# Swin transformer block: layer norms, shifted-window attention and MLP with residuals

A Trainium2 kernel in raw Bass, and a series of changes to it. Each change is traced through the code, then its result is given.

The kernel handles 8 images of 16 windows, and most queues run a loop over p that covers 64 window pairs, the tensor queue working 4 pairs ahead on the first scores. For each pair the tensor queue computes query-major scores (`scores_s1`) for the row maxima, key-major scores (`scores_s2`) for the exponentials, and the products with the values (`weighted_values`). The vector queue takes maxima and norms, the scalar queue copies projections and applies Exp and Gelu, the gpsimd queue shares the norm work, and the sync queue moves split query and key parts and maxima into `q_rows` and `k_rows`. PSUM tiles such as `Q0`, `Q1`, `ps1`, `ps2`, `pav` and `pch` are reused many times, and counting semaphores (`mT_done`, `mmid_done`, `s2_done`, `va_done` and others) order every hand-over between queues.

## The inputs

The reference program's inputs, by name, type and shape:

~~~text
x: float32 [8, 16, 128, 32]
L0_conv_g1: float32 [32]
L0_conv_b1: float32 [32]
L0_conv_qkv_w: float32 [32, 96]
L0_conv_qkv_b: float32 [96]
L0_conv_rpb: float32 [441, 4]
L0_conv_proj_w: float32 [32, 32]
L0_conv_proj_b: float32 [32]
L0_conv_g2: float32 [32]
L0_conv_b2: float32 [32]
L0_conv_fc1_w: float32 [32, 128]
L0_conv_fc1_b: float32 [128]
L0_conv_fc2_w: float32 [128, 32]
L0_conv_fc2_b: float32 [32]
~~~

## The kernel

This version passes the check below. Parts that the changes do not touch are left out, as marked.

~~~python
from contextlib import ExitStack
import concourse.bass as bass
from concourse import mybir
B, H, W, C = 8, 16, 128, 32
HEADS, HD = 4, 8
WH, WW, SHIFT = 4, 32, 2
TOK = WH * WW
GW = W // WW
NG = H // WH
WPI = GW * NG
F = 4 * C
IMG = WPI * C
SCALE = HD ** -0.5
EPS = 1e-5
SLOT_PARTS = ((0, 0, 0, 1, 2, 1), (2, 1, 0, 0, 0, 1))
HIGH, MID, LOW = 0, 1, 2
AUX = 6
NBUF = 3
ROW = GW * 2 * NG * TOK
PAIRS = B * WPI // 2
PPI = WPI // 2
GROUPS = PAIRS // 2
OCTETS = PAIRS // 4
LEAD = 4
AV_LAG = 2
NPROB = 4
_WIDTHS = dict(g1=1, b1=1, qkb=1, qks=1, colscale=128, wqk=128, ident=128, id3=32,
# ... lines 28 to 32 left out
NPCOL = _at
PSPLIT = PCOL["g2"][0]
def swin_kernel(nc, x, params, rel_i_in, rel_j_in, aux_in, scratch, rel_scratch, out):
    fp32, bf16 = mybir.dt.float32, mybir.dt.bfloat16
    ALU, ACT, AX = mybir.AluOpType, mybir.ActivationFunctionType, mybir.AxisListType
    with ExitStack() as ctx:
        def sb(name, shape, dt=fp32):
            return ctx.enter_context(nc.sbuf_tensor(name, shape, dt))
        def sem(name):
            return ctx.enter_context(nc.semaphore(name))
        def two(name):
            return [sem(name + "0"), sem(name + "1")]
        X = sb("X", [128, B * IMG])
        par = sb("par", [128, NPCOL])
        def P(name):
            lo, hi = PCOL[name]
            return par[:, lo:hi]
# ... lines 50 to 94 left out
        def psum(name, cols):
            return ctx.enter_context(nc.psum_tensor(name, [128, cols], fp32))
# ... lines 97 to 100 left out
        def first_home(j):
            return ps2 if j in (1, 3) else ps1
        def mlp_home(m, lo):
            return (pav, pch)[m % 2] if m < B - 1 else (Q1 if lo else Q0)
# ... lines 105 to 138 left out
        def after(eng, s, count):
            if count > 0:
                eng.wait_ge(s, count)
        def first_norm(n):
            return (1, 0) if n == 1 else (0, max(n - 1, 0))
        def second_norm(m):
            return 1, m + 1
        def img(b):
            return X[:, b * IMG:(b + 1) * IMG]
        def per_window(t):
            return t.rearrange("p (n c) -> p n c", c=C)
        def slot(n, i):
            return i if n == 0 else 1 - i
        def low_parts(n, i):
            return 2 * n + i if n else 1
        def gather_first(eng, part, qk):
            eng.wait_ge(d_scr[part], 16)
            eng.wait_ge((zero_q, zero_k)[qk][0], 1)
            for s in range(6):
                if SLOT_PARTS[qk][s] == part:
                    dst = (q_rows, k_rows)[qk][s:128:8, 0, :].rearrange("p (a n) -> p a n", n=512)
                    src = scratch[0, part].rearrange("u a k e n -> k e (u a) n")[qk]
                    eng.dma_start(dst[:, 4:8], src[:, 4:8]).then_inc(d_first, 16)
        def window_rows(P_, hh, wi):
            at = ((P_ % PPI // 2 * 2 + hh) * NG + 2 * (P_ % 2) + wi) * TOK
            return slice(at, at + TOK)
        def gathered(n):
            return 16 * (13 * (n // NBUF) + (12 if n % NBUF else 0))
        def gather(eng, n, part, qk):
            eng.wait_ge(d_scr[part], 16 * (n + 1))
            if n >= NBUF:
                eng.wait_ge(s2_done, PPI * (n - NBUF + 1))
            else:
                eng.wait_ge((zero_q, zero_k)[qk][n], 1)
            for s in range(6):
                if SLOT_PARTS[qk][s] == part:
                    dst = (q_rows, k_rows)[qk][s:128:8, n % NBUF, :].rearrange("p (a n) -> p a n", n=512)
                    src = scratch[n % 2, part].rearrange("u a k e n -> k e (u a) n")[qk]
                    eng.dma_start(dst, src).then_inc(d_qk[n % NBUF], 16)
        FIRST = -LEAD
        @block.sync
        def _(sp):
            sp.dma_start(img(0), x[:, 0:IMG]).then_inc(d_x[0], 16)
            sp.dma_start(img(1), x[:, IMG:2 * IMG]).then_inc(d_x[1], 16)
            sp.dma_start(par[:, PSPLIT:], params[:, PSPLIT:]).then_inc(d_par[1], 16)
            sp.dma_start(prob[:, 2, 0:512], rel_j_in).then_inc(d_relraw, 16)
            sp.dma_start(img(2), x[:, 2 * IMG:3 * IMG]).then_inc(d_x[2], 16)
            sp.dma_start(prob[:, 0, 0:512], rel_i_in).then_inc(d_reli, 16)
            sp.dma_start(aux_first[:].bitcast(fp32),
                         aux_in.rearrange("k j n -> (k j) n")[:, 0:ROW // 4].rearrange("r (a n) -> a r n", n=256)) \
                .then_inc(d_aux_first, 16)
            def aux_rows(i):
                lo = 0 if i else ROW // 2
                sp.wait_ge(zero_q[i], 1)
                sp.dma_start(q_rows[AUX:128:8, i, lo:].bitcast(fp32), aux_in[0, :, lo // 2:]).then_inc(d_aux[i], 16)
                sp.wait_ge(zero_k[i], 1)
                sp.dma_start(k_rows[AUX:128:8, i, lo:].bitcast(fp32), aux_in[1, :, lo // 2:]).then_inc(d_aux[i], 16)
            for i in range(2):
                aux_rows(i)
# ... lines 198 to 201 left out
            def scatter(n, part):
                if n > 2:
                    sp.wait_ge(d_qk[(n - 2) % NBUF], gathered(n - 2))
                if n == 2:
                    sp.wait_ge(d_first, 192)
                sp.wait_ge((hi_done, mid_done, lo_done)[part], low_parts(n, 1) if part == LOW else 2 * n + 2)
                sp.dma_start(scratch[n % 2, part].rearrange("u a k e n -> (a k e) u n"),
                             parts[:, n % 2, part, :, :]).then_inc(d_scr[part], 16)
            def clear_max(n):
                sp.wait_ge(s2_done, PPI * (n - NBUF + 1))
                dst = q_rows[AUX:128:32, n % NBUF, :].bitcast(fp32)
                sp.dma_start(dst, aux_in[0, 0:1, :].to_broadcast([4, ROW // 2])).then_inc(d_qk[n % NBUF], 16)
            def send_max(k):
                b, wx = k // GW, k % GW
                for at, t, done in ((AUX, m_hi, mhi_done), (AUX + 32, m_mid, mmid_done)):
                    sp.wait_ge(done, k + 1)
                    sp.dma_start(q_rows[at:128:64, b % NBUF, wx * 1024:(wx + 1) * 1024],
                                 t[:, k % 2, :]).then_inc(d_m[k % 2], 16)
            def scatter_first(part):
                sp.wait_ge((hi_done, mid_done, lo_done)[part], low_parts(0, 1) if part == LOW else 2)
                sp.dma_start(scratch[0, part, 1].rearrange("a k e n -> (a k e) n"),
                             parts[:, 0, part, 1, :]).then_inc(d_scr[part], 16)
            scatter_first(HIGH)
            sp.wait_ge(d_relscr, 48)
            sp.dma_start(rel_j[0:96].rearrange("p c e h n -> p (c e h n)"),
                         rel_scratch.rearrange("a j c n -> (a j) (c n)")).then_inc(d_relj, 16)
            scatter_first(MID)
            gather_first(sp, HIGH, 0)
            scatter_first(LOW)
            gather_first(sp, HIGH, 1)
            gather_first(sp, LOW, 0)
            gather_first(sp, LOW, 1)
            for p in range(FIRST, PAIRS):
                b, s = p // PPI, p % PPI
                n = b + 2
                if p % 2 == 0 and 0 <= (p + 2) // 2 < GROUPS:
                    send_max((p + 2) // 2)
                if s == 0 and 2 <= b + 1 < B:
                    gather(sp, b + 1, LOW, 0)
                    gather(sp, b + 1, LOW, 1)
                if p == -2:
                    scatter(1, HIGH)
                    scatter(1, MID)
                    gather(sp, 1, HIGH, 0)
                if p == 0:
                    scatter(1, LOW)
                    gather(sp, 1, HIGH, 1)
                    gather(sp, 1, MID, 0)
                    gather(sp, 1, LOW, 0)
# ... lines 251 to 272 left out
            for half in range(2):
                sp.wait_ge(res_done, B + half)
                sp.dma_start(out[:, (B - 1) * IMG + 256 * half:(B - 1) * IMG + 256 * (half + 1)],
                             res[:, 1, 256 * half:256 * (half + 1)]).then_inc(d_out[1], 16)
            sp.wait_ge(d_out[0], 16 * (B // 2))
            sp.wait_ge(d_out[1], 16 * (B // 2 + 1))
        @block.gpsimd
        def _(pool):
            pool.memset(sel[:].rearrange("p k s n -> p (k s n)").bitcast(fp32), 0.0).then_inc(sel_zero, 1)
            pool.memset(q_rows[:, 0, ROW // 2:].bitcast(fp32), 0.0).then_inc(zero_q[0], 1)
            pool.memset(neghalf[:], -0.5).then_inc(half_ready, 1)
            def values_home(i):
                pool.memset(va[:, i], 0.0).then_inc(va_ready, 1)
                pool.wait_ge(va_ready, 2 * i + 1)
                pool.memset(va[:, i, 16:].rearrange("p (n c) -> p n c", c=32)[:, :, HD:HD + 1],
                            1.0).then_inc(va_ready, 1)
# ... lines 289 to 300 left out
            def mean_of(t):
                i, seq = t
                pool.wait_ge(sum_done[i], seq + 1)
                after(pool, xc_done[i], seq)
                pool.tensor_scalar(mean[:, i, :], ssum[:, i, :], 1.0 / C, None, ALU.mult).then_inc(mean_done[i], 1)
            def variance_of(t):
                i, seq = t
                pool.wait_ge(vsum_done[i], seq + 1)
                after(pool, rstd_done[i], seq)
                pool.tensor_scalar(var[:, i, :], vsum[:, i, :], 1.0 / C, EPS, ALU.mult, ALU.add).then_inc(var_done[i], 1)
# ... lines 311 to 317 left out
            def power(t):
                i, seq = t
                pool.wait_ge(var_done[i], seq + 1)
                after(pool, yn_done[i], seq)
                pool.tensor_tensor(rstd[:, i, :], var[:, i, :], neghalf[:], ALU.pow).then_inc(rstd_done[i], 1)
            def scale(t):
                i, seq = t
                pool.wait_ge(rstd_done[i], seq + 1)
                pool.wait_ge(xc_done[i], seq + 1)
                if i == 1 and seq:
                    after(pool, yT2_done, seq - 1)
                else:
                    after(pool, yTp_done[i], seq)
                pool.tensor_tensor(per_window(yn[:, i, :]), per_window(xc[:, i, :]),
                                   rstd[:, i, :].unsqueeze(2).to_broadcast([128, WPI, C]),
                                   ALU.mult).then_inc(yn_done[i], 1)
            def low_part(n, i):
                pool.wait_ge(mid_done, 2 * n + i + 1)
                after(pool, d_scr[LOW], 16 * (n - 1))
                u = slot(n, i)
                pool.tensor_tensor(parts[:, n % 2, LOW, u, :], rest[:, u, :], parts[:, n % 2, MID, u, :],
                                   ALU.subtract).then_inc(lo_done, 1)
            def square(t):
                i, seq = t
                pool.wait_ge(xc_done[i], seq + 1)
                pool.wait_ge(vsum_done[i], seq)
                pool.tensor_tensor(sq[:, i, :], xc[:, i, :], xc[:, i, :], ALU.mult).then_inc(sq_done[i], 1)
            def add_proj_bias(b):
                pool.wait_ge(pb_ready, 1)
                pool.wait_ge(xc_done[first_norm(b)[0]], first_norm(b)[1] + 1)
                pool.tensor_tensor(per_window(img(b)), per_window(img(b)),
                                   pb[:].unsqueeze(1).to_broadcast([128, WPI, C]), ALU.add).then_inc(xpb_done, 1)
            def add_mlp_bias(m):
                pool.wait_ge(xc_done[1], m + 2)
                pool.tensor_tensor(per_window(img(m)), per_window(img(m)),
                                   P("fc2b").unsqueeze(1).to_broadcast([128, WPI, C]), ALU.add).then_inc(xmb_done, 1)
# ... lines 354 to 399 left out
        def _(dve):
            dve.memset(zero[:], 0.0).then_inc(zero_ready, 1)
            dve.memset(k_rows[:, 0, ROW // 2:].bitcast(fp32), 0.0).then_inc(zero_k[0], 1)
            def sums(t, n):
                i, seq = t
                after(dve, xc_done[i], seq)
                dve.tensor_reduce(ssum[:, i, :], per_window(img(n)), AX.X, ALU.add).then_inc(sum_done[i], 1)
            def means(t, n):
                i, seq = t
                sums(t, n)
                dve.wait_ge(sum_done[i], seq + 1)
                dve.tensor_scalar(mean[:, i, :], ssum[:, i, :], 1.0 / C, None, ALU.mult).then_inc(mean_done[i], 1)
            def square_sums(t):
                i, seq = t
                dve.wait_ge(sq_done[i], seq + 1)
                after(dve, rstd_done[i], seq)
                dve.tensor_reduce(vsum[:, i, :], per_window(sq[:, i, :]), AX.X, ALU.add).then_inc(vsum_done[i], 1)
            def variances(t):
                i, seq = t
                square_sums(t)
                dve.wait_ge(vsum_done[i], seq + 1)
                dve.tensor_scalar(var[:, i, :], vsum[:, i, :], 1.0 / C, EPS, ALU.mult, ALU.add).then_inc(var_done[i], 1)
# ... lines 422 to 428 left out
            def scale(t):
                i, seq = t
                if i == 1 and seq:
                    after(dve, yT2_done, seq - 1)
                dve.wait_ge(rstd_done[i], seq + 1)
                dve.tensor_tensor(per_window(yn[:, i, :]), per_window(xc[:, i, :]),
                                  rstd[:, i, :].unsqueeze(2).to_broadcast([128, WPI, C]),
                                  ALU.mult).then_inc(yn_done[i], 1)
# ... lines 437 to 445 left out
            def row_max(j):
                k = j // 2
                if j % 2 == 0:
                    after(dve, mT_done, k - 1)
                dve.wait_ge(s1_done, j + 1)
                dst = negm[:, k % 2].rearrange("p (a g) -> p a g", g=NG)[:, :, 2 * (j % 2):2 * (j % 2) + 2]
                dve.tensor_reduce(dst, first_home(j)[:].rearrange("p (a u n) -> p a u n", u=2, n=TOK), AX.X, ALU.max,
                                  negate=True).then_inc(max_done, 1)
            def middle_max(k):
                dve.wait_ge(mhi_done, k + 1)
                after(dve, d_m[k % 2], 32 * (k // 2))
                dve.tensor_tensor(m_mid[:, k % 2, :], Q1[0:16, 0:TOK], m_hi[:, k % 2, :],
                                  ALU.subtract).then_inc(mmid_done, 1)
            def normalize(q):
# ... lines 460 to 464 left out
                dve.tensor_tensor(onorm[:].rearrange("p (n d) -> p n d", d=HD), o[:, :, 0:HD],
                                  rec[:].unsqueeze(2).to_broadcast([128, 32, HD]), ALU.mult).then_inc(on_done, 1)
            def add_attention(q):
                dve.wait_ge(proj_done, q + 1)
# ... lines 469 to 472 left out
            def mlp_tokens(m, lo=0, hi=512):
                dve.wait_ge(fc2_done, m + 1 + lo // 256)
                after(dve, res_done, m)
                dve.transpose(m_tok[:, lo:hi], mlp_home(m, lo)[:, lo:hi]).then_inc(mtok_done, 1)
            def add_residual(m, lo=0, hi=512):
                dve.wait_ge(mtok_done, m + 1 + lo // 256)
                dve.wait_ge(xmb_done, m + 1)
                after(dve, d_out[m % 2], 16 * (m // 2))
                dve.tensor_tensor(res[:, m % 2, lo:hi], m_tok[:, lo:hi], img(m)[:, lo:hi], ALU.add).then_inc(res_done, 1)
            def channels_second(m):
                i, seq = second_norm(m)
                dve.wait_ge(yn_done[i], seq + 1)
                dve.transpose(yT2[:, m, :], yn[:, i, :]).then_inc(yT2_done, 1)
            def square(t):
                i, seq = t
                dve.wait_ge(xc_done[i], seq + 1)
                after(dve, vsum_done[i], seq)
                dve.tensor_tensor(sq[:, i, :], xc[:, i, :], xc[:, i, :], ALU.mult).then_inc(sq_done[i], 1)
# ... lines 491 to 493 left out
            dve.wait_ge(d_par[0], 16)
            dve.tensor_tensor(wqk_c[:], P("wqk"), P("colscale"), ALU.mult).then_inc(w_ready, 1)
            dve.wait_ge(w_ready, 1)
            dve.tensor_scalar(wqk[:], wqk_c[:], P("g1"), None, ALU.mult).then_inc(w_ready, 1)
            variances(first_norm(0))
            dve.wait_ge(d_x[1], 16)
# ... lines 500 to 509 left out
            dve.tensor_copy(b1wide[:], P("b1").to_broadcast([128, 128])).then_inc(w_ready, 1)
            dve.tensor_scalar(wv[:], P("wv"), P("g1"), None, ALU.mult).then_inc(w_ready, 1)
            dve.tensor_scalar(w1[:], P("w1"), P("g2"), None, ALU.mult).then_inc(w_ready, 1)
            dve.wait_ge(d_x[2], 16)
            means(first_norm(2), 2)
# ... lines 515 to 520 left out
            dve.wait_ge(b_ps, 2)
            dve.tensor_scalar(v_bias[:], Q0[:, 0:128], P("vb"), None, ALU.add).then_inc(b_ready, 1)
            dve.wait_ge(mid_done, 1)
            dve.wait_ge(rest_done, 1)
            dve.tensor_tensor(parts[:, 0, LOW, 0, :], rest[:, 0, :], parts[:, 0, MID, 0, :], ALU.subtract) \
                .then_inc(lo_first, 1)
            dve.tensor_tensor(f_bias[:], Q0[:, 128:129], P("fc1b"), ALU.add).then_inc(b_ready, 1)
            dve.wait_ge(pb_ps, 1)
            dve.tensor_tensor(pb[:], Q0[:, 256:256 + C], P("pb"), ALU.add).then_inc(pb_ready, 1)
            dve.wait_ge(sel_done, 1)
            dve.tensor_copy(k_rows[:, 0, 0:1024], ps2[:]).then_inc(k_first, 1)
            dve.wait_ge(sel_done, 2)
            dve.tensor_copy(k_rows[:, 0, 1024:1536], pch[:]).then_inc(k_first, 1)
            row_max(0)
            row_max(1)
# ... lines 536 to 541 left out
            def copy_oT(q):
                dve.wait_ge(av_done, 4 * q + 4)
                dve.wait_ge(otok_done, q)
                dve.tensor_copy(oT[:], pav[:]).then_inc(oT_done, 1)
            def copy_onT(q):
                dve.wait_ge(onTp_done, q + 1)
                dve.wait_ge(proj_done, q)
                dve.tensor_copy(onT[:], pch[:, 0:256]).then_inc(onT_done, 1)
            for p in range(PAIRS):
# ... lines 551 to 560 left out
                    remainder(n, s // 2, (Q1, Q0)[s // 2])
                if s == 6 and 0 <= b - 2 < B - 2:
                    channels_second(b - 2)
                if s == 4 and 0 <= b - 1 < B - 2:
                    dve.wait_ge(x2_done, 2 * b)
                    sums(second_norm(b - 1), b - 1)
                if s == 5 and 3 <= b + 3 < B:
                    square_sums(first_norm(b + 3))
                if s == 7 and 0 <= b - 1 < B - 2:
                    square_sums(second_norm(b - 1))
                if s == 7 and b == B - 1:
                    scale(second_norm(b - 1))
                if p % 2 == 0 and 0 <= (p + 2) // 2 < GROUPS:
                    middle_max((p + 2) // 2)
                if 0 <= p < PAIRS - LEAD:
                    row_max(p + LEAD)
                if s == 4 and b == B - 1:
                    dve.wait_ge(x2_done, 2 * b)
                    means(second_norm(b - 1), b - 1)
                    center(second_norm(b - 1), b - 1)
                    square(second_norm(b - 1))
                    variances(second_norm(b - 1))
            add_attention(OCTETS - 2)
            channels_second(B - 2)
            copy_oT(OCTETS - 1)
            normalize(OCTETS - 1)
# ... lines 587 to 605 left out
            for half in range(2):
                lo, hi = 256 * half, 256 * (half + 1)
                dve.wait_ge(fc2_done, B + half)
                dve.transpose(res[:, (B - 1) % 2, lo:hi], mlp_home(B - 1, lo)[:, lo:hi]).then_inc(res_done, 1)
        @block.scalar
        def _(act):
            def square(t):
                i, seq = t
                act.wait_ge(xc_done[i], seq + 1)
                after(act, vsum_done[i], seq)
                act.activation(sq[:, i, :], xc[:, i, :], ACT.Square).then_inc(sq_done[i], 1)
            def copy_yT(n, src):
                i, seq = first_norm(n)
                act.wait_ge(yTp_done[i], seq + 1)
                after(act, vp_done, n - 1)
                act.activation(yT[:, n % 2, :], src, ACT.Copy).then_inc(yT_done, 1)
            def high_part(n, i, src):
                act.wait_ge(qk_done, n + 1)
                after(act, d_scr[HIGH], 16 * (n - 1))
                act.activation(parts[:, n % 2, HIGH, slot(n, i), :], src, ACT.Identity,
                               bias=qk_bias[:]).then_inc(hi_done, 1)
            def middle_part(n, i):
                act.wait_ge(rest_done, 2 * n + i + 1)
                after(act, d_scr[MID], 16 * (n - 1))
                act.activation(parts[:, n % 2, MID, slot(n, i), :], rest[:, slot(n, i), :], ACT.Copy).then_inc(mid_done, 1)
            def values(n):
                act.wait_ge(vp_done, n + 1)
                after(act, av_done, PPI * (n - 1))
                act.activation(va[:, n % 2, 16:].rearrange("p (n c) -> p n c", c=32)[:, :, 0:HD],
                               Q0.rearrange("p (n c) -> p n c", c=HD), ACT.Copy).then_inc(va_done, 1)
            def high_max(k):
                act.wait_ge(mT_done, k + 1)
                after(act, d_m[k % 2], 32 * (k // 2))
                act.activation(m_hi[:, k % 2, :], Q1[0:16, 0:TOK], ACT.Copy).then_inc(mhi_done, 1)
            def exponential(j):
                act.wait_ge(s2_done, j + 1)
                after(act, av_done, j - NPROB + 1)
                act.activation(prob[:, j % NPROB, :], ps2[:], ACT.Exp).then_inc(exp_done, 1)
            def gelu(m, half):
                act.wait_ge(fc1_done, 2 * m + half + 1)
                after(act, fc2_done, m - 1)
                act.activation(hT[m % 2][:, 1024 * half:1024 * (half + 1)], FC1[(2 * m + half) % 3][:], ACT.Gelu,
                               bias=f_bias[:]).then_inc(gelu_done, 1)
            act.dma_start(par[:, 0:PSPLIT], params[:, 0:PSPLIT]).then_inc(d_par[0], 16)
            act.wait_ge(zero_ready, 1)
            act.activation(k_rows[:, 1, :].bitcast(fp32), zero[:].to_broadcast([128, ROW // 2]),
                           ACT.Copy).then_inc(zero_k[1], 1)
            act.activation(q_rows[:, 1, :].bitcast(fp32), zero[:].to_broadcast([128, ROW // 2]),
                           ACT.Copy).then_inc(zero_q[1], 1)
            square(first_norm(0))
            act.wait_ge(d_par[0], 16)
            act.activation(ident_b[:], P("ident"), ACT.Copy).then_inc(ident_ready, 1)
            square(first_norm(1))
            act.wait_ge(d_par[1], 16)
            act.activation(id3_b[:], P("id3"), ACT.Copy).then_inc(ident_ready, 1)
            act.wait_ge(d_relraw, 16)
            act.activation(rel_parts[:, HIGH, :], rel_raw, ACT.Copy).then_inc(relj_hi, 1)
            copy_yT(0, Q0)
            act.wait_ge(relj_rest, 1)
            act.activation(rel_parts[:, MID, :], rel_rest, ACT.Copy).then_inc(relj_mid, 1)
            act.wait_ge(d_reli, 16)
            act.activation(rel_i[:].rearrange("p e h n -> p (e h n)"), prob[:, 0, 0:512],
                           ACT.Copy).then_inc(reli_ready, 1)
            act.wait_ge(b_ready, 1)
            high_part(0, 0, pch[:])
# ... lines 671 to 674 left out
            act.wait_ge(sel_done, 1)
            act.activation(q_rows[:, 0, 0:1024], ps1[:], ACT.Copy).then_inc(q_first, 1)
            act.wait_ge(sel_done, 2)
            act.activation(k_rows[:, 0, 1536:2048], pav[:], ACT.Copy).then_inc(k_last, 1)
            act.activation(q_rows[:, 0, 1024:2048], pq[:], ACT.Copy).then_inc(q_first, 1)
            square(first_norm(2))
            gather_first(act, MID, 0)
            gather_first(act, MID, 1)
            for p in range(FIRST, PAIRS):
# ... lines 684 to 692 left out
                if p % 4 == 3 and 0 <= (p - 7) // 4 < OCTETS:
                    q = (p - 7) // 4
                    act.wait_ge(onTp_done, q + 1)
                    after(act, proj_done, q)
                    act.activation(onT[:], pch[:, 0:256], ACT.Copy).then_inc(onT_done, 1)
                if s == 5 and 1 <= b + 1 < B:
                    if b == 0:
                        act.wait_ge(va_ready, 4)
                    values(b + 1)
                if p % 4 == 1 and 0 <= (p - 5) // 4 < OCTETS:
                    q = (p - 5) // 4
                    act.wait_ge(av_done, 4 * q + 4)
                    after(act, otok_done, q)
                    act.activation(oT[:], pav[:], ACT.Copy).then_inc(oT_done, 1)
                if p % 2 == 0 and 0 <= (p + 2) // 2 < GROUPS:
                    high_max((p + 2) // 2)
                if 0 <= p < PAIRS:
                    exponential(p)
                if p == 0:
                    gather(act, 1, MID, 1)
                if p >= 0 and n < B and s in (1, 3):
                    middle_part(n, s // 2)
                if p == -1:
                    act.wait_ge(va_ready, 2)
                    values(0)
                    high_part(1, 0, pav[:])
                    high_part(1, 1, pch[:])
                    middle_part(1, 0)
# ... lines 721 to 730 left out
            for lo in (0, 256):
                dst = hT[(B - 1) % 2][:, 1024:2048].rearrange("p (w n) -> p w n", n=512)[:, :, lo:lo + 256]
                src = FC1[(2 * B - 1) % 3][:].rearrange("p (w n) -> p w n", n=512)[:, :, lo:lo + 256]
                act.activation(dst, src, ACT.Gelu, bias=f_bias[:]).then_inc(gelu_done, 1)
        @block.tensor
        def _(pe):
            def transpose_first(n, dst):
                i, seq = first_norm(n)
                pe.wait_ge(yn_done[i], seq + 1)
                for g in range(NG):
                    mm = pe.transpose(dst[:, 128 * g:128 * (g + 1)], yn[:, i, 128 * g:128 * (g + 1)], P("ident"))
                mm.then_inc(yTp_done[i], 1)
            def project_qk(n, banks):
                pe.wait_ge(yT_done, n + 1)
                for u in range(2):
                    mm = pe.matmul(banks[u], wqk[64 * u:64 * (u + 1), :], yT[64 * u:64 * (u + 1), n % 2, :],
                                   start=True, stop=True)
                mm.then_inc(qk_done, 1)
            def project_v(n):
                for g in range(NG):
                    mm = pe.matmul(Q0[:, 128 * g:128 * (g + 1)], yT[:, n % 2, 128 * g:128 * (g + 1)], wv[:],
                                   start=True, stop=True)
                mm.then_inc(vp_done, 1)
            def transpose_max(k):
                pe.wait_ge(max_done, 2 * k + 2)
                if k:
                    pe.wait_ge(mmid_done, k)
                if k % 4 == 2 and 2 <= (k + 2) // 4 + 1 < B:
                    pe.wait_ge(rest_done, 2 * ((k + 2) // 4 + 1) + 1)
                else:
                    pe.wait_ge(yT_done, 2)
                pe.transpose(Q1[0:16, 0:TOK], negm[:, k % 2, :], P("ident")).then_inc(mT_done, 1)
            def bias_s1(j):
                home = first_home(j)
                if j < 2:
                    pe.wait_ge(q_first, 1)
                    pe.wait_ge(k_first, 1)
                elif j < LEAD:
                    after(pe, max_done, j - 1)
                else:
                    pe.wait_ge(max_done, j)
                for c in range(2):
                    for e in range(2):
                        pe.matmul(home[64 * c:64 * (c + 1), 512 * e:512 * (e + 1)],
                                  ident_b[64 * e:64 * (e + 1), 64 * e:64 * (e + 1)],
                                  rel_i[64 * e:64 * (e + 1), c].unsqueeze(2).to_broadcast([64, 2, 2, TOK]),
                                  start=True, stop=False)
            def scores_s1(j):
                b, home = j // PPI, first_home(j)
                if j == 2:
                    pe.wait_ge(q_first, 2)
                    pe.wait_ge(k_first, 2)
                    pe.wait_ge(k_last, 1)
                if j == 4:
                    pe.wait_ge(d_first, 192)
                if j == (0 if b else 4) + PPI * b and b < NBUF:
                    pe.wait_ge(d_aux[b], 32)
                if j % PPI == 0 and b:
                    pe.wait_ge(d_qk[b % NBUF], gathered(b))
                for hh in range(2):
                    for wi in range(2):
                        rows = window_rows(j, hh, wi)
                        at = 256 * hh + 128 * wi
                        for e in range(2):
                            mm = pe.matmul(home[:, 512 * e + at:512 * e + at + TOK],
                                           q_rows[64 * e:64 * e + 64, b % NBUF, rows],
                                           k_rows[64 * e:64 * e + 64, b % NBUF, rows],
                                           start=False, stop=hh == 1 and wi == 1)
                mm.then_inc(s1_done, 1)
            def bias_s2(j):
                if j == 0:
                    pe.wait_ge(max_done, LEAD)
                    pe.wait_ge(d_relj, 16)
                    pe.wait_ge(ident_ready, 2)
                after(pe, exp_done, j)
                for e in range(2):
                    for c in range(GW):
                        pe.matmul(ps2[32 * c:32 * (c + 1), 512 * e:512 * (e + 1)], id3_b[0:96, :],
                                  rel_j[0:96, c, e].unsqueeze(2).to_broadcast([96, 2, 2, TOK]),
                                  start=True, stop=False)
            def scores_s2(j):
                b, k = j // PPI, j // 2
                if j % 2 == 0:
                    pe.wait_ge(d_m[k % 2], 32 * (k // 2 + 1))
                for hh in range(2):
                    for wi in range(2):
                        rows = window_rows(j, hh, wi)
                        at = 256 * hh + 128 * wi
                        for e in range(2):
                            mm = pe.matmul(ps2[:, 512 * e + at:512 * e + at + TOK],
                                           k_rows[64 * e:64 * e + 64, b % NBUF, rows],
                                           q_rows[64 * e:64 * e + 64, b % NBUF, rows],
                                           start=False, stop=hh == 1 and wi == 1)
                mm.then_inc(s2_done, 1)
            def weighted_values(j):
                b = j // PPI
                if j % PPI == 0:
                    pe.wait_ge(va_done, b + 1)
                if j % 4 == 0:
                    after(pe, oT_done, j // 4)
                if j == 0:
                    pe.wait_ge(rest_done, 4)
                pe.wait_ge(exp_done, j + 1)
                for wi in range(2):
                    g, wx = 2 * (j % 2) + wi, j % PPI // 2
                    for h in range(HEADS):
                        at = 16 * (1 - wi) + ((g * GW + wx) * HEADS + h) * 32
                        src = (h % 2) * 512 + (h // 2) * 256 + wi * 128
                        mm = pe.matmul(pav[32 * h:32 * (h + 1), 128 * (j % 4):128 * (j % 4 + 1)],
                                       va[:, b % 2, at:at + 32], prob[:, j % NPROB, src:src + 128],
                                       start=wi == 0, stop=wi == 1)
                mm.then_inc(av_done, 1)
            def fc1(m):
                pe.wait_ge(yT2_done, m + 1)
                if m == 0:
                    pe.wait_ge(max_done, PAIRS)
                    pe.wait_ge(mmid_done, GROUPS)
                    pe.wait_ge(va_done, B)
                else:
                    pe.wait_ge(gelu_done, 2 * m - 1)
                if m == 1:
                    pe.wait_ge(exp_done, PAIRS)
                for wx in range(GW):
                    bank = FC1[(2 * m + wx // 2) % 3][:, 512 * (wx % 2):512 * (wx % 2 + 1)]
                    mm = pe.matmul(bank, w1[32 * wx:32 * (wx + 1), :], yT2[32 * wx:32 * (wx + 1), m, :], start=True,
                                   stop=True)
                    if wx % 2 == 1:
                        mm.then_inc(fc1_done, 1)
            def fc2_last():
                pe.wait_ge(xT_done, 1)
                for lo in (0, 256):
                    pe.matmul(mlp_home(B - 1, lo)[:, lo:lo + 256], P("ident"), xT[:, lo:lo + 256], start=True, stop=False)
                for half in range(2):
                    lo, hi = 256 * half, 256 * (half + 1)
                    pe.wait_ge(gelu_done, 2 * B + half)
                    for wx in range(GW):
                        mm = pe.matmul(mlp_home(B - 1, lo)[32 * wx:32 * (wx + 1), lo:hi], P("w2"),
                                       hT[(B - 1) % 2][:, 512 * wx + lo:512 * wx + hi], start=False, stop=True)
                    mm.then_inc(fc2_done, 1)
            def fc2(m):
                pe.wait_ge(gelu_done, 2 * m + (2 if m < B - 1 else 0))
                if m == 0:
                    pe.wait_ge(oT_done, OCTETS)
# ... lines 874 to 880 left out
                for lo, hi in parts_of:
                    for wx in range(GW):
                        mm = pe.matmul(mlp_home(m, lo)[32 * wx:32 * (wx + 1), lo:hi], P("w2"),
                                       hT[m % 2][:, 512 * wx + lo:512 * wx + hi], start=True, stop=True)
                    mm.then_inc(fc2_done, 1)
            pe.wait_ge(w_ready, 1)
            mm = pe.matmul(ps1[:, 0:1], wqk_c[0:64, :], P("b1")[0:64, :], start=True, stop=True)
            mm.then_inc(b_ps, 1)
            def keep_busy(count, home):
                for _ in range(count):
                    pe.matmul(home, P("ident"), P("ident"), start=True, stop=True)
            def select_rows(blocks, homes, spare=0):
                for part in (3, HIGH, MID, LOW):
# ... lines 894 to 898 left out
                    for qk in range(2):
                        for i, a in enumerate(blocks):
                            rows = slice(32 * a, 32 * a + 32)
                            src = aux_first[rows, :] if part == 3 else parts[rows, 0, part, 0, :]
                            mm = pe.matmul(homes[qk][i], sel[rows, qk, part, :], src, start=part == 3, stop=part == LOW)
                mm.then_inc(sel_done, 1)
            keep_busy(10, ps2[:, 0:128])
            transpose_first(0, Q0)
# ... lines 907 to 912 left out
            pe.matmul(Q0[:, 0:128], P("wv"), b1wide[:], start=True, stop=True)
            pe.matmul(Q0[:, 128:129], P("w1")[0:32, :], P("b2")[0:32, :], start=True, stop=True).then_inc(b_ps, 1)
            transpose_first(1, Q1)
            pe.wait_ge(sel_ready, 8)
            pe.wait_ge(d_aux_first, 16)
            select_rows((0, 1), ((ps1[:, 0:512], ps1[:, 512:1024]), (ps2[:, 0:512], ps2[:, 512:1024])), spare=1)
            pe.wait_ge(b_ready, 3)
            pe.matmul(Q0[:, 256:256 + C], v_bias[:], P("wpb"), start=True, stop=True).then_inc(pb_ps, 1)
            keep_busy(2, Q1[:, 0:128])
            pe.wait_ge(pb_ready, 1)
# ... lines 923 to 928 left out
            def tokens_first(q):
                pe.wait_ge(oT_done, q + 1)
                after(pe, x2_done, q)
                for u in range(4):
                    mm = pe.transpose(pch[:, 128 * u:128 * (u + 1)], oT[:, 128 * u:128 * (u + 1)], P("ident"))
                mm.then_inc(otok_done, 1)
            def channels_first(q):
                pe.wait_ge(on_done, q + 1)
                for t in range(2):
                    mm = pe.transpose(pch[:, 128 * t:128 * (t + 1)], onorm[:, 128 * t:128 * (t + 1)], P("ident"))
                mm.then_inc(onTp_done, 1)
            def project_out(q):
                pe.wait_ge(onT_done, q + 1)
                for t in range(2):
                    mm = pe.matmul(pch[:, 128 * t:128 * (t + 1)], onT[:, 128 * t:128 * (t + 1)], P("wp"),
                                   start=True, stop=True)
                mm.then_inc(proj_done, 1)
            for p in range(FIRST, PAIRS):
                b, s = p // PPI, p % PPI
# ... lines 948 to 952 left out
                if p >= 0 and n < B:
                    if s == 0 and b:
                        pe.wait_ge(va_done, n - 1)
                        transpose_first(n, Q0)
                    if s == 1:
                        pe.wait_ge(mmid_done, (p - 1 + 2) // 2 + 1)
                        project_qk(n, (Q0, Q1))
                if p % 4 == 2 and 0 <= (p - 6) // 4 < OCTETS:
                    tokens_first((p - 6) // 4)
                if s == 5 and 1 <= b + 1 < B:
                    if n < B:
                        pe.wait_ge(rest_done, 2 * n + 2)
                    project_v(b + 1)
                if p < 0:
                    bias_s1(p + LEAD)
                    scores_s1(p + LEAD)
                if p == -3:
                    pe.wait_ge(q_first, 2)
                    keep_busy(3, Q0[:, 0:128])
                if p == -1:
                    project_v(0)
                if 0 <= p - AV_LAG < PAIRS:
                    weighted_values(p - AV_LAG)
                if 0 <= p < PAIRS:
                    bias_s2(p)
                if p % 2 == 0 and 0 <= (p + 2) // 2 < GROUPS:
                    transpose_max((p + 2) // 2)
                if p == -2:
                    pe.wait_ge(k_first, 2)
                    pe.wait_ge(k_last, 1)
                    project_qk(1, (pch[:], pav[:]))
                if 0 <= p < PAIRS - LEAD:
                    bias_s1(p + LEAD)
                if p == 0:
                    pe.wait_ge(va_done, n - 1)
                    transpose_first(n, Q0)
                if 0 <= p < PAIRS:
                    scores_s2(p)
                if 0 <= p < PAIRS - LEAD:
                    scores_s1(p + LEAD)
                if p == PAIRS - 2:
                    fc1(0)
            project_out(OCTETS - 2)
            weighted_values(PAIRS - 2)
            weighted_values(PAIRS - 1)
            tokens_first(OCTETS - 1)
            fc1(1)
            channels_first(OCTETS - 1)
            fc2(0)
            project_out(OCTETS - 1)
# ... lines 1003 to 1008 left out
def _to_tokens(x):
    import numpy as np
    x = np.roll(x, (-SHIFT, -SHIFT), axis=(1, 2))
    x = x.reshape(B, NG, WH, GW, WW, C).transpose(2, 4, 0, 1, 3, 5)
    return np.ascontiguousarray(x.reshape(TOK, B * IMG))
def _from_tokens(y):
    import numpy as np
    y = y.reshape(WH, WW, B, NG, GW, C).transpose(2, 3, 0, 4, 1, 5).reshape(B, H, W, C)
    return np.ascontiguousarray(np.roll(y, (SHIFT, SHIFT), axis=(1, 2)))
def _pack(p):
    import numpy as np
    a = np.zeros((128, NPCOL), np.float32)
    def put(name, v):
        lo, hi = PCOL[name]
        a[:, lo:hi] = v
    def part(name):
        lo, hi = PCOL[name]
        return a[:, lo:hi]
    for n, k in (("g1", "g1"), ("b1", "b1"), ("g2", "g2"), ("b2", "b2")):
        put(n, np.tile(p[k], GW)[:, None])
    put("fc1b", p["fc1_b"][:, None])
    scale = np.tile(np.repeat([SCALE, 1.0], 16), 4).astype(np.float32)
    put("qks", scale[:, None])
    put("colscale", scale[None, :])
    put("vb", np.tile(p["qkv_b"][2 * C:], GW)[:, None])
# ... lines 1034 to 1036 left out
    put("w1", np.tile(p["fc1_w"], (GW, 1)))
    put("w2", p["fc2_w"])
    put("id3", np.tile(np.eye(32, dtype=np.float32), (4, 1)))
# ... lines 1040 to 1085 left out
def kernel(**inputs):
# ... lines 1087 to 1093 left out
    ins = [nc.dram_tensor(k, v.shape, mybir.dt.float32, kind="ExternalInput").ap() for k, v in arrays.items()]
    scratch = nc.dram_tensor("slots", (2, 3, 2, 4, 2, 16, 512), mybir.dt.bfloat16, kind="Internal").ap()
    out = nc.dram_tensor("y_tok", (TOK, B * IMG), mybir.dt.float32, kind="ExternalOutput").ap()
    rel_scratch = nc.dram_tensor("bias_parts", (3, 32, GW, 512), mybir.dt.bfloat16, kind="Internal").ap()
# ... lines 1098 to 1101 left out
~~~

## The check

Each version is built for the chip and then run in the instruction-level simulator with its race detector on. The run must end, and the outputs must be finite and agree with the reference within bounds. A version can fail by a data race (a PSUM bank conflict among them), a semaphore race, a deadlock, NaN or inf, wrong values, a read of memory that it has not written, or a refusal by the build. The simulator fills memory that was never written with NaN and refuses most reads of bytes that still belong to an earlier tile.

## Change 1, to the kernel above

~~~diff
--- before.py
+++ after.py
@@ -176,6 +176,10 @@
                     src = scratch[n % 2, part].rearrange("u a k e n -> k e (u a) n")[qk]
                     eng.dma_start(dst, src).then_inc(d_qk[n % NBUF], 16)
         FIRST = -LEAD
+        def max_group(p):
+            if p == FIRST + 2:
+                return 0
+            return (p + 1) // 2 if p % 2 == 1 and 0 < (p + 1) // 2 < GROUPS else None
         @block.sync
         def _(sp):
             sp.dma_start(img(0), x[:, 0:IMG]).then_inc(d_x[0], 16)
@@ -234,8 +238,8 @@
             for p in range(FIRST, PAIRS):
                 b, s = p // PPI, p % PPI
                 n = b + 2
-                if p % 2 == 0 and 0 <= (p + 2) // 2 < GROUPS:
-                    send_max((p + 2) // 2)
+                if max_group(p) is not None:
+                    send_max(max_group(p))
                 if s == 0 and 2 <= b + 1 < B:
                     gather(sp, b + 1, LOW, 0)
                     gather(sp, b + 1, LOW, 1)
@@ -570,8 +574,8 @@
                     square_sums(second_norm(b - 1))
                 if s == 7 and b == B - 1:
                     scale(second_norm(b - 1))
-                if p % 2 == 0 and 0 <= (p + 2) // 2 < GROUPS:
-                    middle_max((p + 2) // 2)
+                if max_group(p) is not None:
+                    middle_max(max_group(p))
                 if 0 <= p < PAIRS - LEAD:
                     row_max(p + LEAD)
                 if s == 4 and b == B - 1:
@@ -704,8 +708,8 @@
                     act.wait_ge(av_done, 4 * q + 4)
                     after(act, otok_done, q)
                     act.activation(oT[:], pav[:], ACT.Copy).then_inc(oT_done, 1)
-                if p % 2 == 0 and 0 <= (p + 2) // 2 < GROUPS:
-                    high_max((p + 2) // 2)
+                if max_group(p) is not None:
+                    high_max(max_group(p))
                 if 0 <= p < PAIRS:
                     exponential(p)
                 if p == 0:
@@ -963,6 +967,8 @@
                     if n < B:
                         pe.wait_ge(rest_done, 2 * n + 2)
                     project_v(b + 1)
+                if p > 0 and max_group(p) is not None:
+                    transpose_max(max_group(p))
                 if p < 0:
                     bias_s1(p + LEAD)
                     scores_s1(p + LEAD)
@@ -975,9 +981,8 @@
                     weighted_values(p - AV_LAG)
                 if 0 <= p < PAIRS:
                     bias_s2(p)
-                if p % 2 == 0 and 0 <= (p + 2) // 2 < GROUPS:
-                    transpose_max((p + 2) // 2)
                 if p == -2:
+                    transpose_max(0)
                     pe.wait_ge(k_first, 2)
                     pe.wait_ge(k_last, 1)
                     project_qk(1, (pch[:], pav[:]))
~~~

The change adds `max_group` and moves the row-maximum work for each group after the first from even steps to the following odd step, with the tensor queue's `transpose_max` now ahead of that step's `bias_s1` and `weighted_values`. Two things are to be checked: whether every `mmid_done` count awaited before `project_qk` depends only on transposes queued earlier, and whether `d_m` reaches each count `scores_s2` awaits.

At p = 1 (b = 0, s = 1, n = 2) the tensor queue reaches `pe.wait_ge(mmid_done, (p - 1 + 2) // 2 + 1)`, a wait for 2, ahead of `project_qk(n, (Q0, Q1))`. `max_group` returns 0 at p = -2, None at p = 0 and 1 at p = 1. Within p = 1 the new `transpose_max(max_group(p))` stands after `project_v(b + 1)`, so it is behind that wait; only `transpose_max(0)` precedes it.

The second increment of `mmid_done` comes from `middle_max(1)`, which awaits `mhi_done` at 2. That comes from `high_max(1)`, which awaits `mT_done` at 2. That comes from `transpose_max(1)`, which the tensor queue cannot reach while `mmid_done` is 1. The circle is closed. Any `high_part` of image 2 also awaits `qk_done` at 3, the increment of the blocked `project_qk`.

For `d_m`, `send_max` adds 2 × 16 = 32 per group, and `max_group` yields all 32 groups, so the totals fit `32 * (k // 2 + 1)`. Yet `send_max(1)` needs `mhi_done` at 2 as well, and the queues already stand still at p = 1.

Verdict: it deadlocks.

Result: the version deadlocked.

~~~text
DeadlockException: Deadlock detected!
simulate(): machine quiescent with 8 timeline(s) still parked — deadlock:
  Core 0: ACT waits for PE, PE waits for DVE, DVE waits for ACT.
  Core 0: ACT is stuck at I-1532 (EventSemaphore, just before kernel.py:629): qk_done (Sem178) is 2 and must be >= 3. PE I-2286 (Matmult, kernel.py:750) would add 1, but comes 2 instructions after I-2284, where PE is stuck; 5 more instructions would add to it.
  Core 0: PE is stuck at I-2284 (EventSemaphore, just before kernel.py:750): mmid_done (Sem189) is 1 and must be >= 2. DVE I-892 (TensorTensor, kernel.py:461) would add 1, but comes 1 instruction after I-890, where DVE is stuck; 30 more instructions would add to it.
[cut]
~~~

## Change 2, to the kernel above

~~~diff
--- before.py
+++ after.py
@@ -742,14 +742,20 @@
                 mm.then_inc(yTp_done[i], 1)
             def project_qk(n, banks):
                 pe.wait_ge(yT_done, n + 1)
-                for u in range(2):
-                    mm = pe.matmul(banks[u], wqk[64 * u:64 * (u + 1), :], yT[64 * u:64 * (u + 1), n % 2, :],
-                                   start=True, stop=True)
+                for c in range(2):
+                    for u in range(2):
+                        rows, cols = slice(64 * u, 64 * (u + 1)), slice(64 * c, 64 * (c + 1))
+                        mm = pe.matmul(banks[u][cols, :], wqk[rows, cols], yT[rows, n % 2, :], start=True, stop=True)
                 mm.then_inc(qk_done, 1)
             def project_v(n):
+                pe.wait_ge(mmid_done, max(PPI * n // 2, 1))
                 for g in range(NG):
-                    mm = pe.matmul(Q0[:, 128 * g:128 * (g + 1)], yT[:, n % 2, 128 * g:128 * (g + 1)], wv[:],
-                                   start=True, stop=True)
+                    for c in range(2):
+                        at = 128 * g + 64 * c
+                        for u in range(2):
+                            rows = slice(64 * u, 64 * (u + 1))
+                            mm = pe.matmul((Q0, Q1)[u][64 * c:64 * (c + 1), 64 * g:64 * (g + 1)],
+                                           yT[rows, n % 2, at:at + 64], wv[rows, rows], start=True, stop=True)
                 mm.then_inc(vp_done, 1)
             def transpose_max(k):
                 pe.wait_ge(max_done, 2 * k + 2)
~~~

The change splits `project_qk` and `project_v` into 64-by-64 matmuls, writes the value projection into 256 columns each of `Q0` and `Q1`, and adds an `mmid_done` wait. Two things are to be checked: whether no `transpose_max` overwrites projected values in `Q1` before they are read, and whether `values` reads exactly the columns `project_v` writes, in the order `weighted_values` expects in `va`.

`project_v(n)` for n of 1 or more stands at p = 8n - 3 and awaits `mmid_done` at 4n. The last group transposed before it is 4n - 1, at p = 8n - 4, so `middle_max` has read every earlier maximum in `Q1`. The next, `transpose_max(4n)` at p = 8n - 2, awaits `max_done`, `mmid_done` and `yT_done` but not `va_done`. It writes `Q1[0:16, 0:TOK]` over projected values with no wait for their copy. That overwrite reaches no result here, because `values` takes nothing from `Q1`.

`values` still copies `Q0.rearrange("p (n c) -> p n c", c=HD)`, 512 columns into 64 blocks, and `weighted_values` takes block (g * 4 + wx) * 4 + h, which is column 128g + 32wx + 8h of `Q0`. The new `project_v` puts windows wx = 0, 1 at column 64g + 32wx + 8h of `Q0`, and wx = 2, 3 in `Q1`.

The two agree only for g = 0 with wx = 0 or 1. Window (0, 2) reads column 64, which holds window (1, 0). For g = 2 and 3 the columns are 256 to 511, which `project_v` no longer writes. Fourteen of 16 windows multiply their weights by wrong values.

Verdict: it gives wrong values.

Result: the version gave wrong values.

~~~text
output 0 (8, 16, 128, 32): relative error 6.188e-01 (under 2e-2 is asked for); farthest at (6, 1, 42, 17): -1.9958230257034302 for 4.97415018081665
~~~

## Change 3, to the kernel above

~~~diff
--- before.py
+++ after.py
@@ -176,6 +176,13 @@
                     src = scratch[n % 2, part].rearrange("u a k e n -> k e (u a) n")[qk]
                     eng.dma_start(dst, src).then_inc(d_qk[n % NBUF], 16)
         FIRST = -LEAD
+        def max_group(p):
+            if p == FIRST + 2:
+                return 0
+            if p < 0 or p % PPI not in (0, 3, 5, 7):
+                return None
+            k = p // 2 + 1 if p % PPI == 0 else (p + 1) // 2
+            return k if k < GROUPS else None
         @block.sync
         def _(sp):
             sp.dma_start(img(0), x[:, 0:IMG]).then_inc(d_x[0], 16)
@@ -234,8 +241,8 @@
             for p in range(FIRST, PAIRS):
                 b, s = p // PPI, p % PPI
                 n = b + 2
-                if p % 2 == 0 and 0 <= (p + 2) // 2 < GROUPS:
-                    send_max((p + 2) // 2)
+                if max_group(p) is not None:
+                    send_max(max_group(p))
                 if s == 0 and 2 <= b + 1 < B:
                     gather(sp, b + 1, LOW, 0)
                     gather(sp, b + 1, LOW, 1)
@@ -570,8 +577,8 @@
                     square_sums(second_norm(b - 1))
                 if s == 7 and b == B - 1:
                     scale(second_norm(b - 1))
-                if p % 2 == 0 and 0 <= (p + 2) // 2 < GROUPS:
-                    middle_max((p + 2) // 2)
+                if max_group(p) is not None:
+                    middle_max(max_group(p))
                 if 0 <= p < PAIRS - LEAD:
                     row_max(p + LEAD)
                 if s == 4 and b == B - 1:
@@ -704,8 +711,8 @@
                     act.wait_ge(av_done, 4 * q + 4)
                     after(act, otok_done, q)
                     act.activation(oT[:], pav[:], ACT.Copy).then_inc(oT_done, 1)
-                if p % 2 == 0 and 0 <= (p + 2) // 2 < GROUPS:
-                    high_max((p + 2) // 2)
+                if max_group(p) is not None:
+                    high_max(max_group(p))
                 if 0 <= p < PAIRS:
                     exponential(p)
                 if p == 0:
@@ -963,6 +970,8 @@
                     if n < B:
                         pe.wait_ge(rest_done, 2 * n + 2)
                     project_v(b + 1)
+                if p % 2 == 1 and max_group(p) is not None:
+                    transpose_max(max_group(p))
                 if p < 0:
                     bias_s1(p + LEAD)
                     scores_s1(p + LEAD)
@@ -975,9 +984,8 @@
                     weighted_values(p - AV_LAG)
                 if 0 <= p < PAIRS:
                     bias_s2(p)
-                if p % 2 == 0 and 0 <= (p + 2) // 2 < GROUPS:
-                    transpose_max((p + 2) // 2)
                 if p == -2:
+                    transpose_max(0)
                     pe.wait_ge(k_first, 2)
                     pe.wait_ge(k_last, 1)
                     project_qk(1, (pch[:], pav[:]))
~~~

The change adds `max_group`, which places the row-maximum work at steps 0, 3, 5 and 7 of each image, and guards it by that function on the sync, vector, scalar and tensor queues. Two things are to be checked: whether the tensor queue issues `transpose_max` for every group the other queues handle, and whether `project_qk`'s `mmid_done` wait needs only groups transposed before it.

`max_group` returns group 0 at p = -2, and in each image groups at s = 0, 3, 5 and 7, except at s = 7 of the last image: p = 0 gives 1, p = 3 gives 2, p = 5 gives 3, p = 7 gives 4, p = 8 gives 5. The sync, vector and scalar queues act on all of them. The tensor queue has two calls: `if p % 2 == 1 and max_group(p) is not None:` and `transpose_max(0)` under `if p == -2:`. Neither fires at s = 0, so groups 1, 5, 9 and on to 29 are never transposed, and `mT_done` can gain 24 increments for 32 groups.

At p = 0 the scalar queue enters `high_max(1)`, which awaits `mT_done` at 2; only `transpose_max(0)` has counted, so it stands at 1. The vector queue enters `middle_max(1)`, which awaits `mhi_done` at 2 from that `high_max(1)`.

At p = 1 the tensor queue awaits `mmid_done` at (1 - 1 + 2) // 2 + 1 = 2 before `project_qk`, and that increment is `middle_max(1)`. The next `mT_done` increment is `transpose_max(2)` at p = 3, behind this wait. Tensor waits for vector, vector for scalar, scalar for tensor.

Verdict: it deadlocks.

Result: the version deadlocked.

~~~text
DeadlockException: Deadlock detected!
simulate(): machine quiescent with 8 timeline(s) still parked — deadlock:
  Core 0: ACT waits for PE, PE waits for DVE, DVE waits for ACT.
  Core 0: ACT is stuck at I-1526 (Activation, kernel.py:646): mT_done (Sem187) is 1 and must be >= 2. PE I-2362 (Matmult, kernel.py:769) would add 1, but comes 69 instructions after I-2284, where PE is stuck; 22 more instructions would add to it.
  Core 0: PE is stuck at I-2284 (EventSemaphore, just before kernel.py:753): mmid_done (Sem189) is 1 and must be >= 2. DVE I-886 (TensorTensor, kernel.py:464) would add 1, but DVE is stuck at it; 30 more instructions would add to it.
[cut]
~~~

## Change 4, to the kernel above

~~~diff
--- before.py
+++ after.py
@@ -742,19 +742,26 @@
                 mm.then_inc(yTp_done[i], 1)
             def project_qk(n, banks):
                 pe.wait_ge(yT_done, n + 1)
-                for u in range(2):
-                    mm = pe.matmul(banks[u], wqk[64 * u:64 * (u + 1), :], yT[64 * u:64 * (u + 1), n % 2, :],
-                                   start=True, stop=True)
+                for c in range(2):
+                    for u in range(2):
+                        rows, cols = slice(64 * u, 64 * (u + 1)), slice(64 * c, 64 * (c + 1))
+                        mm = pe.matmul(banks[u][cols, :], wqk[rows, cols], yT[rows, n % 2, :], start=True, stop=True)
                 mm.then_inc(qk_done, 1)
             def project_v(n):
+                pe.wait_ge(mmid_done, max(PPI * n // 2, 1))
                 for g in range(NG):
-                    mm = pe.matmul(Q0[:, 128 * g:128 * (g + 1)], yT[:, n % 2, 128 * g:128 * (g + 1)], wv[:],
-                                   start=True, stop=True)
+                    for c in range(2):
+                        at = 128 * g + 64 * c
+                        for u in range(2):
+                            rows = slice(64 * u, 64 * (u + 1))
+                            mm = pe.matmul((Q0, Q1)[u][64 * c:64 * (c + 1), 64 * g:64 * (g + 1)],
+                                           yT[rows, n % 2, at:at + 64], wv[rows, rows], start=True, stop=True)
                 mm.then_inc(vp_done, 1)
             def transpose_max(k):
                 pe.wait_ge(max_done, 2 * k + 2)
                 if k:
                     pe.wait_ge(mmid_done, k)
+                    pe.wait_ge(va_done, min((2 * k + 1) // PPI + 1, B))
                 if k % 4 == 2 and 2 <= (k + 2) // 4 + 1 < B:
                     pe.wait_ge(rest_done, 2 * ((k + 2) // 4 + 1) + 1)
                 else:
@@ -791,11 +798,13 @@
                     for wi in range(2):
                         rows = window_rows(j, hh, wi)
                         at = 256 * hh + 128 * wi
-                        for e in range(2):
-                            mm = pe.matmul(home[:, 512 * e + at:512 * e + at + TOK],
-                                           q_rows[64 * e:64 * e + 64, b % NBUF, rows],
-                                           k_rows[64 * e:64 * e + 64, b % NBUF, rows],
-                                           start=False, stop=hh == 1 and wi == 1)
+                        for c in range(2):
+                            half = slice(rows.start + 64 * c, rows.start + 64 * (c + 1))
+                            for e in range(2):
+                                mm = pe.matmul(home[64 * c:64 * (c + 1), 512 * e + at:512 * e + at + TOK],
+                                               q_rows[64 * e:64 * e + 64, b % NBUF, half],
+                                               k_rows[64 * e:64 * e + 64, b % NBUF, rows],
+                                               start=False, stop=hh == 1 and wi == 1)
                 mm.then_inc(s1_done, 1)
             def bias_s2(j):
                 if j == 0:
@@ -816,11 +825,13 @@
                     for wi in range(2):
                         rows = window_rows(j, hh, wi)
                         at = 256 * hh + 128 * wi
-                        for e in range(2):
-                            mm = pe.matmul(ps2[:, 512 * e + at:512 * e + at + TOK],
-                                           k_rows[64 * e:64 * e + 64, b % NBUF, rows],
-                                           q_rows[64 * e:64 * e + 64, b % NBUF, rows],
-                                           start=False, stop=hh == 1 and wi == 1)
+                        for c in range(2):
+                            half = slice(rows.start + 64 * c, rows.start + 64 * (c + 1))
+                            for e in range(2):
+                                mm = pe.matmul(ps2[64 * c:64 * (c + 1), 512 * e + at:512 * e + at + TOK],
+                                               k_rows[64 * e:64 * e + 64, b % NBUF, half],
+                                               q_rows[64 * e:64 * e + 64, b % NBUF, rows],
+                                               start=False, stop=hh == 1 and wi == 1)
                 mm.then_inc(s2_done, 1)
             def weighted_values(j):
                 b = j // PPI
@@ -834,7 +845,7 @@
                 for wi in range(2):
                     g, wx = 2 * (j % 2) + wi, j % PPI // 2
                     for h in range(HEADS):
-                        at = 16 * (1 - wi) + ((g * GW + wx) * HEADS + h) * 32
+                        at = 16 * (1 - wi) + (((wx // 2 * NG + g) * 2 + wx % 2) * HEADS + h) * 32
                         src = (h % 2) * 512 + (h // 2) * 256 + wi * 128
                         mm = pe.matmul(pav[32 * h:32 * (h + 1), 128 * (j % 4):128 * (j % 4 + 1)],
                                        va[:, b % 2, at:at + 32], prob[:, j % NPROB, src:src + 128],
@@ -981,13 +992,13 @@
                     pe.wait_ge(k_first, 2)
                     pe.wait_ge(k_last, 1)
                     project_qk(1, (pch[:], pav[:]))
+                if 0 <= p < PAIRS:
+                    scores_s2(p)
                 if 0 <= p < PAIRS - LEAD:
                     bias_s1(p + LEAD)
                 if p == 0:
                     pe.wait_ge(va_done, n - 1)
                     transpose_first(n, Q0)
-                if 0 <= p < PAIRS:
-                    scores_s2(p)
                 if 0 <= p < PAIRS - LEAD:
                     scores_s1(p + LEAD)
                 if p == PAIRS - 2:
~~~

The change splits the projections and both score products into 64-partition halves, spreads `project_v` over `Q0` and `Q1`, reindexes `va` in `weighted_values`, adds waits, and issues `scores_s2` earlier. Two things are to be checked: whether the new `va_done` wait in `transpose_max` needs only projections queued earlier, and whether `values` fills `va` from the columns `project_v` writes, in the order `weighted_values` reads.

`min((2 * k + 1) // PPI + 1, B)` equals k // 4 + 1, and `transpose_max(k)` stands at p = 2k - 2. Groups 1 to 3 ask for `va_done` at 1, fed by `project_v(0)` at p = -1. Group 4m stands at p = 8m - 2 and asks for m + 1, fed by `project_v(m)` at p = 8m - 3; group 28 at p = 54 asks for 8, fed at p = 53. On the scalar queue `values(m)` at p = 8m - 3 precedes `high_max(4m)` at p = 8m - 2. This wait needs only earlier projections.

`project_v` writes `(Q0, Q1)[u]` at column 64g + 32(wx % 2) + 8h with u = wx // 2, using columns 0 to 255 of each. `values` is unchanged: block i of `va` receives column 8i of `Q0`, for all 512 columns. `weighted_values` now asks for block 32(wx // 2) + 8g + 4(wx % 2) + h, which is column 256(wx // 2) + 64g + 32(wx % 2) + 8h of `Q0`.

For wx = 0 and 1 that is the written column. For wx = 2 and 3 it lies in 256 to 511 of `Q0`, while the projection sits in `Q1`. At p = 1 `project_qk(2, (Q0, Q1))` filled all of `Q0`, and `project_v(1)` replaced only its first half, so half the windows are weighted with leftovers.

Verdict: it gives wrong values.

Result: the version gave wrong values.

~~~text
output 0 (8, 16, 128, 32): relative error 4.684e-01 (under 2e-2 is asked for); farthest at (1, 15, 0, 13): 1.5842047929763794 for -4.24055290222168
~~~

## Change 5, to the kernel above

~~~diff
--- before.py
+++ after.py
@@ -791,11 +791,13 @@
                     for wi in range(2):
                         rows = window_rows(j, hh, wi)
                         at = 256 * hh + 128 * wi
-                        for e in range(2):
-                            mm = pe.matmul(home[:, 512 * e + at:512 * e + at + TOK],
-                                           q_rows[64 * e:64 * e + 64, b % NBUF, rows],
-                                           k_rows[64 * e:64 * e + 64, b % NBUF, rows],
-                                           start=False, stop=hh == 1 and wi == 1)
+                        for c in range(2):
+                            half = slice(rows.start + 64 * c, rows.start + 64 * (c + 1))
+                            for e in range(2):
+                                mm = pe.matmul(home[64 * c:64 * (c + 1), 512 * e + at:512 * e + at + TOK],
+                                               q_rows[64 * e:64 * e + 64, b % NBUF, half],
+                                               k_rows[64 * e:64 * e + 64, b % NBUF, rows],
+                                               start=False, stop=hh == 1 and wi == 1)
                 mm.then_inc(s1_done, 1)
             def bias_s2(j):
                 if j == 0:
~~~

The change splits each `scores_s1` matmul into two that take 64 columns of `q_rows` each and write 64 partitions of `home`. Two things are to be checked: whether each half accumulates onto the partitions and columns that `bias_s1` started for the same queries, and whether the single `s1_done` increment on the last matmul covers every half in both banks before `row_max` reads.

`bias_s1` writes `home[64 * c:64 * (c + 1), 512 * e:512 * (e + 1)]` with `start=True`: partitions 64c to 64c + 63, which are queries 64c onwards, over all 512 columns of bank e. Each new matmul takes queries `rows.start + 64 * c` onwards and writes the same 64 partitions, at columns 512e + 256hh + 128wi. Per bank that makes 4 column blocks times 2 halves, so each element gets one bias and one score product over the same 64 rows.

The Trainium skill, page "PSUM — Partial Sum Buffer", says that a first matmul clears bits only in its bank and the 32-partition quadrants it writes. The c = 1 bias clears quadrants 2 and 3 and leaves the bits of 0 and 1 set, so every `start=False` half accumulates. Row tile e writes only bank e, and the two column tiles write disjoint quadrants.

`mm` ends as the matmul with hh = wi = c = e = 1, the last of 16, and carries one `s1_done` increment, so `row_max(j)` still awaits j + 1. The page "TensorE: Matmul & The Clock Gate" states that matmuls complete in program order, so that increment follows all halves in both banks.

Verdict: it passes the check.

Result: the version passed the check.

## Change 6, to the kernel above

~~~diff
--- before.py
+++ after.py
@@ -834,7 +834,7 @@
                 for wi in range(2):
                     g, wx = 2 * (j % 2) + wi, j % PPI // 2
                     for h in range(HEADS):
-                        at = 16 * (1 - wi) + ((g * GW + wx) * HEADS + h) * 32
+                        at = 16 * (1 - wi) + (((wx // 2 * NG + g) * 2 + wx % 2) * HEADS + h) * 32
                         src = (h % 2) * 512 + (h // 2) * 256 + wi * 128
                         mm = pe.matmul(pav[32 * h:32 * (h + 1), 128 * (j % 4):128 * (j % 4 + 1)],
                                        va[:, b % 2, at:at + 32], prob[:, j % NPROB, src:src + 128],
~~~

The change alters the offset `at` with which `weighted_values` picks a 32-column block of `va`, ordering blocks by `wx // 2`, `g`, `wx % 2` and head. Two things are to be checked: whether every offset, with its `16 * (1 - wi)` shift, stays inside `va` and selects the intended padding, and whether the block order equals that in which `project_v` and `values` fill `va`.

The old block number (g * 4 + wx) * 4 + h runs over 0 to 63. The new one is 32(wx // 2) + 8g + 4(wx % 2) + h, which also takes each of 0 to 63 once, so `at` spans the same range, 16 to 63 * 32. `values_home` zeroes `va` and sets column `HD` of each block to 1.0, and `values` writes only `0:HD`. For wi = 0 the slice starts at a block; for wi = 1 it starts 16 columns before, in zero padding. Bounds and padding hold.

`project_v` writes window (g, wx), head h, at column 128g + 32wx + 8h of `Q0`, and `values` copies column 8i to block i, so the window lies in block 16g + 4wx + h. The diff touches neither.

With u = wx // 2, the two numbers agree when 32u + 8g = 16g + 8u, that is g = 3u: g = 0 with wx = 0, 1, and g = 3 with wx = 2, 3. Pair j = 0 with wi = 1 is window (1, 0): its values are in block 16 + h, yet block 8 + h is read, which holds window (0, 2). Twelve of 16 windows apply their softmax weights to another window's values.

Verdict: it gives wrong values.

Result: the version gave wrong values.

~~~text
output 0 (8, 16, 128, 32): relative error 5.939e-01 (under 2e-2 is asked for); farthest at (6, 1, 42, 17): -1.6998306512832642 for 4.97415018081665
~~~
